# A change to a kernel

A Trainium2 kernel in Tile for eight cores. Each change is traced through the code before it is run; then its result is given, and at the end why.

## The inputs

From the reference program:

~~~python
kernel_name = 'mk_seq_postln_d1_jaxref_r8_f08679'
~~~

The reference program's inputs, by name, type and shape, before any split over the cores:

~~~text
L0_attn_x: bfloat16 [16, 512, 128]
L0_attn_W_kv: bfloat16 [128, 32]
L0_attn_g_kv: bfloat16 [32]
L0_attn_W_kdec: bfloat16 [32, 128]
L0_attn_W_vdec: bfloat16 [32, 128]
L0_attn_W_q: bfloat16 [128, 64]
L0_attn_W_qdec: bfloat16 [64, 128]
L0_attn_W_krope: bfloat16 [128, 512]
L0_attn_W_qrope: bfloat16 [64, 512]
L0_attn_W_o: bfloat16 [128, 128]
L0_ffn_router_w: bfloat16 [16, 128]
L0_ffn_correction_bias: bfloat16 [16]
L0_ffn_gate_w: bfloat16 [16, 128, 32]
L0_ffn_up_w: bfloat16 [16, 128, 32]
L0_ffn_down_w: bfloat16 [16, 32, 128]
L0_ffn_shared_gate_w: bfloat16 [256, 128]
L0_ffn_shared_up_w: bfloat16 [256, 128]
L0_ffn_shared_down_w: bfloat16 [128, 256]
~~~

## The kernel

This version passes the check below. Lines that stand in the diff are not repeated here, as marked.

~~~python
import numpy as np
import concourse.bass as bass
from concourse import mybir
dt = mybir.dt
AF = mybir.ActivationFunctionType
ALU = mybir.AluOpType
AX = mybir.AxisListType
BF = dt.bfloat16
F32 = dt.float32
def input_shard_spec():
    return {"L0_attn_x": (("core_a", "core_b", "hbm"), None, None)}
def _consts():
    inv_freq = 1.0 / 10000.0 ** (np.arange(0, 32, 2, dtype=np.float32) / 32)
    t = np.arange(512, dtype=np.float32)
    fr = np.outer(t, inv_freq).astype(np.float32)
    cos, sin = np.cos(fr).T, np.sin(fr).T
    cs = np.zeros((128, 2, 512), np.float32)
    for p in range(128):
        d = p % 32
        cs[p, 0] = cos[d % 16]
        cs[p, 1] = -sin[d] if d < 16 else sin[d - 16]
    gm = np.zeros((128, 4), np.float32)
    for p in range(128):
        gm[p, (p % 32) // 8] = 1.0
    ee = np.zeros((16, 512), np.float32)
    for e in range(16):
        ee[e, 32 * e:32 * e + 32] = 1.0
    return cs, gm, ee
def kernel(tc, ins, outs):
    nc = tc.nc
    I = {k.replace("L0_attn_", "").replace("L0_ffn_", "f_"): v for k, v in ins.items()}
    out = outs[0]
    cs_np, gm_np, ee_np = _consts()
    import ml_dtypes
    bf = ml_dtypes.bfloat16
    ident_d = nc.inline_tensor(np.eye(128).astype(bf), name="c_ident")
    cs_d = nc.inline_tensor(cs_np.astype(bf), name="c_cs")
    gm_d = nc.inline_tensor(gm_np.astype(np.float32), name="c_gm")
    ee_d = nc.inline_tensor(ee_np.astype(bf), name="c_ee")
    SCALE = float(1.0 / np.sqrt(np.float32(40.0)))
    with (
        tc.sbuf_pool(name="w", bufs=1) as wp,
# ... lines 43 to 50 stand in the diff
        xt = wp.tile([128, 8, 128], BF, name="xt")
        xv = I["x"].rearrange("b (j p) c -> p (b j) c", p=128)
        nc.sync.dma_start(out=xt[:, 0:4, :], in_=xv[:, 0:4, :])
        wkr = wp.tile([128, 512], BF, name="wkr")
        nc.scalar.dma_start(out=wkr[:], in_=I["W_krope"][:, :])
        wq2 = wp.tile([128, 2, 64], BF, name="wq2")
        nc.gpsimd.dma_start(out=wq2[:, 0, :], in_=I["W_q"][:, :])
        nc.gpsimd.dma_start(out=wq2[:, 1, :], in_=I["W_q"][:, :])
        wqr = wp.tile([128, 512], BF, name="wqr")
        nc.scalar.dma_start(out=wqr[0:64, :], in_=I["W_qrope"][:, :])
        wqr_t = wp.tile([128, 512], BF, name="wqr_t")
        nc.gpsimd.dma_start(out=wqr_t[64:128, :], in_=I["W_qrope"][:, :])
        cs = wp.tile([128, 2, 512], BF, name="cs")
        nc.sync.dma_start(out=cs[:], in_=cs_d[:, :, :])
        wkv = wp.tile([128, 32], BF, name="wkv")
        nc.sync.dma_start(out=wkv[:], in_=I["W_kv"][:, :])
        wkd0 = wp.tile([32, 128], BF, name="wkd0")
        nc.sync.dma_start(out=wkd0[:], in_=I["W_kdec"][:, :])
        wvd0 = wp.tile([32, 128], BF, name="wvd0")
        nc.sync.dma_start(out=wvd0[:], in_=I["W_vdec"][:, :])
        gkv = wp.tile([32, 1], BF, name="gkv")
        nc.sync.dma_start(out=gkv[:], in_=I["g_kv"][:].unsqueeze(1))
        wqd = wp.tile([64, 128], BF, name="wqd")
        nc.sync.dma_start(out=wqd[:], in_=I["W_qdec"][:, :])
        gm = wp.tile([128, 4], F32, name="gm")
        nc.sync.dma_start(out=gm[:], in_=gm_d[:, :])
        nc.sync.dma_start(out=xt[:, 4:8, :], in_=xv[:, 4:8, :])
        wo = wp.tile([128, 128], BF, name="wo")
        nc.sync.dma_start(out=wo[:], in_=I["W_o"][:, :])
        rw0 = wp.tile([16, 128], BF, name="rw0")
        nc.sync.dma_start(out=rw0[:], in_=I["f_router_w"][:, :])
        cbias0 = wp.tile([128, 16], BF, name="cbias0")
        nc.sync.dma_start(out=cbias0[:], in_=I["f_correction_bias"][:].partition_broadcast(128))
        G = wp.tile([128, 768], BF, name="G")
        U = wp.tile([128, 768], BF, name="U")
        nc.sync.dma_start(out=G[:, 0:512].rearrange("c (e h) -> c e h", e=16), in_=I["f_gate_w"].rearrange("e c h -> c e h"))
        nc.sync.dma_start(out=U[:, 0:512].rearrange("c (e h) -> c e h", e=16), in_=I["f_up_w"].rearrange("e c h -> c e h"))
        D0 = wp.tile([128, 4, 128], BF, name="D0")
        nc.sync.dma_start(out=D0[:], in_=I["f_down_w"].rearrange("(t e) h c -> (e h) t c", t=4))
        sgw = wp.tile([128, 2, 128], BF, name="sgw")
        nc.sync.dma_start(out=sgw[:], in_=I["f_shared_gate_w"].rearrange("(t p) c -> p t c", p=128))
        suw = wp.tile([128, 2, 128], BF, name="suw")
        nc.sync.dma_start(out=suw[:], in_=I["f_shared_up_w"].rearrange("(t p) c -> p t c", p=128))
        sdw = wp.tile([128, 256], BF, name="sdw")
        nc.sync.dma_start(out=sdw[:], in_=I["f_shared_down_w"][:, :])
        ee = wp.tile([16, 512], BF, name="ee")
        nc.sync.dma_start(out=ee[:], in_=ee_d[:, :])
        wkrt = wp.tile([128, 512], BF, name="wkrt")
        kv_ = wkr[:].rearrange("c (h f d) -> c h f d", f=2, d=16)
        ko_ = wkrt[:].rearrange("c (h f d) -> c h f d", f=2, d=16)
        nc.gpsimd.tensor_copy(out=ko_[:, :, 0, :], in_=kv_[:, :, 1, :])
        nc.gpsimd.tensor_copy(out=ko_[:, :, 1, :], in_=kv_[:, :, 0, :])
        qv_ = wqr_t[64:128, :].rearrange("c (h f d) -> c h f d", f=2, d=16)
        qo_ = wqr[64:128, :].rearrange("c (h f d) -> c h f d", f=2, d=16)
        nc.gpsimd.tensor_copy(out=qo_[:, :, 0, :], in_=qv_[:, :, 1, :])
        nc.gpsimd.tensor_copy(out=qo_[:, :, 1, :], in_=qv_[:, :, 0, :])
        gkf = wp.tile([32, 1], F32, name="gkf")
        nc.vector.tensor_copy(out=gkf[:], in_=gkv[:])
        wkd = wp.tile([32, 128], BF, name="wkd")
        nc.vector.tensor_scalar(
            out=wkd[:].rearrange("r (q g c) -> r q g c", q=4, g=4),
            in0=wkd0[:].rearrange("r (g q c) -> r q g c", q=4, g=4),
            scalar1=gkf[:], scalar2=None, op0=ALU.mult)
        wvd = wp.tile([32, 128], BF, name="wvd")
        nc.vector.tensor_scalar(out=wvd[:], in0=wvd0[:], scalar1=gkf[:], scalar2=None, op0=ALU.mult)
        wqd2 = wp.tile([64, 128], BF, name="wqd2")
        nc.vector.tensor_copy(out=wqd2[:].rearrange("r (q g c) -> r q g c", q=4, g=4),
                              in_=wqd[:].rearrange("r (g q c) -> r q g c", q=4, g=4))
        mhalf = wp.tile([128, 4], F32, name="mhalf")
        nc.gpsimd.memset(mhalf[:], -0.5)
        V = wp.tile([128, 8, 16, 9], BF, name="V")
        nc.gpsimd.memset(V[:, :, :, 8:9], 1.0)
        xT = ap_.tile([128, 1024], BF, name="xT")
        Kr = ap_.tile([128, 2, 4, 512], BF, name="Kr")
        Qr = ap_.tile([128, 2, 4, 512], BF, name="Qr")
        Kc = ap_.tile([128, 2, 512], BF, name="Kc")
        Qc = ap_.tile([128, 2, 4, 512], BF, name="Qc")
        qcT = ap_.tile([128, 2, 512], BF, name="qcT")
        kvn = ap_.tile([32, 2, 512], BF, name="kvn")
# ... lines 130 to 241 stand in the diff
            mv = tp.tile([128, 2], F32, name="mv", bufs=4)
            nc.vector.bn_aggr(out=mv[:], in_=st[:])
# ... lines 244 to 277 stand in the diff
            nc.vector.tensor_tensor(out=sb[:], in0=sc[:], in1=cbias[:].unsqueeze(1).broadcast_to([128, NT, 16]), op=ALU.add)
            v = sb[:].rearrange("p t (g a b) -> p (t g) a b", g=4, a=2)
            hi = tp.tile([128, NT * 4, 2], F32, name="hi")
            lo = tp.tile([128, NT * 4, 2], F32, name="lo")
            nc.vector.tensor_tensor(out=hi[:], in0=v[:, :, :, 0], in1=v[:, :, :, 1], op=ALU.max)
            nc.vector.tensor_tensor(out=lo[:], in0=v[:, :, :, 0], in1=v[:, :, :, 1], op=ALU.min)
            m1 = tp.tile([128, NT * 4], F32, name="m1")
            m2 = tp.tile([128, NT * 4], F32, name="m2")
            m3 = tp.tile([128, NT * 4], F32, name="m3")
            nc.vector.tensor_tensor(out=m1[:], in0=hi[:, :, 0], in1=hi[:, :, 1], op=ALU.max)
# ... lines 288 to 295 stand in the diff
            g8 = tp.tile([128, NT, 8], F32, name="g8")
            for i in range(NT):
                nc.vector.max(out=t8[:, i, :], in_=gs[:, i, :])
            nc.vector.memset(t8[:, :, 2:8], 3e38)
            for i in range(NT):
                nc.vector.match_replace(out=g8[:, i, :], in_to_replace=t8[:, i, :], in_values=gs[:, i, :], imm_value=-2e38)
            gb = tp.tile([128, NT, 4], F32, name="gb")
            nc.vector.tensor_scalar(out=gb[:], in0=g8[:, :, 0:4], scalar1=-2e38, scalar2=-1e30, op0=ALU.not_equal, op1=ALU.mult)
# ... lines 304 to 309 stand in the diff
            nc.vector.memset(e8[:, :, 4:8], 3e38)
            er = tp.tile([128, NT, 16], F32, name="er")
            for i in range(NT):
                nc.vector.match_replace(out=er[:, i, :], in_to_replace=e8[:, i, :], in_values=mk[:, i, :], imm_value=-2e38)
            ws = tp.tile([128, NT, 16], F32, name="ws")
            nc.vector.scalar_tensor_tensor(out=ws[:], in0=er[:], scalar=-2e38, in1=sc[:], op0=ALU.is_equal, op1=ALU.mult)
            wsum = tp.tile([128, NT], F32, name="wsum")
            nc.vector.tensor_reduce(out=wsum[:], in_=ws[:], axis=AX.X, op=ALU.add)
            nc.vector.tensor_scalar(out=wsum[:], in0=wsum[:], scalar1=1e-20, scalar2=None, op0=ALU.add)
# ... lines 319 to 383 stand in the diff
            cc.remote_dma_broadcast_einops(every[:], Y[:].rearrange("p t c -> p (t c)"), remote_sem=recv, repeat="R p f -> S p R f")
            cc.wait_inc(recv, 16, acquire=[every[:]])
        ov = out.rearrange("(r b) (j p) c -> p (r b j) c", r=8, p=128)
        nc.sync.dma_start(out=ov[:, 0:32, :], in_=every[:, 0:4, :].rearrange("p r (t c) -> p (r t) c", t=8))
        nc.scalar.dma_start(out=ov[:, 32:64, :], in_=every[:, 4:8, :].rearrange("p r (t c) -> p (r t) c", t=8))
~~~

## The check

Each version is built for the chip and then run in the instruction-level simulator with its race detector on. The run must end, and the outputs must be finite and agree with the reference within bounds. A version can fail by a data race, a semaphore race, a deadlock, NaN or inf, wrong values, a read of memory that it has not written, or a refusal by the build. The simulator fills memory that was never written with NaN and refuses most reads of bytes that still belong to an earlier tile. Tile gives a tile its slot at its first write; tiles of one tag take their slots in the order in which the code first writes them, while other ready work may be reordered; a deadlock over slots is found when the kernel is built.

## Change 1, to the kernel above

~~~diff
--- before.py
+++ after.py
@@ -43,8 +43,8 @@
         tc.sbuf_pool(name="act", bufs=1) as ap_,
         tc.sbuf_pool(name="tmp", bufs=2) as tp,
         tc.psum_pool(name="ps_s", bufs=1) as ps_s,
-        tc.psum_pool(name="ps_o", bufs=1) as ps_o,
-        tc.psum_pool(name="ps_w", bufs=3) as ps_w,
+        tc.psum_pool(name="ps_w", bufs=2) as ps_w,
+        tc.manual_schedule(),
     ):
         ident = wp.tile([128, 128], BF, name="ident")
         nc.sync.dma_start(out=ident[:], in_=ident_d[:, :])
@@ -130,112 +130,130 @@
         R = ap_.tile([128, 8, 16], F32, name="R")
         x1T = ap_.tile([128, 8, 128], BF, name="x1T")
         Y = ap_.tile([128, 8, 128], BF, name="Y")
+        S = ps_s.tile([128, 4, 512], F32, name="S")
+        OB = ps_s.tile([128, 2, 256], F32, name="OB")
+        SM = ps_s.tile([128, 4, 128], F32, name="SM")
+        sm_no = [0]
         def work(dtype=F32, n=512):
             return ps_w.tile([128, n], dtype, name="wk", tag="wk")
+        def small():
+            i = sm_no[0] % 4
+            sm_no[0] += 1
+            return SM[:, i, :]
+        def small_bf():
+            return small().bitcast(BF)
         def project(b):
             t0 = work(BF)
             for j in range(4):
                 nc.tensor.transpose(t0[:, 128 * j:128 * j + 128], xt[:, 4 * b + j, :], ident[:])
             xTb = xT[:, 512 * b:512 * b + 512]
-            nc.scalar.copy(out=xTb, in_=t0[:])
+            nc.scalar.copy(out=xTb[:, 0:256], in_=t0[:, 0:256])
+            nc.vector.tensor_copy(out=xTb[:, 256:512], in_=t0[:, 256:512])
+            yield 0.3
             p = work()
             nc.tensor.matmul(p[:], lhsT=wq2[:].rearrange("c a b -> c (a b)"), rhs=xTb, start=True, stop=True)
             nc.scalar.copy(out=qcT[:, b, :], in_=p[:])
-            p = work()
+            sp = small()
             for j in range(4):
-                nc.tensor.matmul(p[:, 32 * j:32 * j + 32], lhsT=xTb[:, 128 * j:128 * j + 128], rhs=wkv[:], start=True, stop=True)
-            kvp = p[:, 0:128]
+                nc.tensor.matmul(sp[:, 32 * j:32 * j + 32], lhsT=xTb[:, 128 * j:128 * j + 128], rhs=wkv[:], start=True, stop=True)
+            kvr = tp.tile([128, 4, 32], F32, name="kvr")
+            nc.vector.tensor_copy(out=kvr[:].rearrange("p j r -> p (j r)"), in_=sp)
+            yield 0.2
             sq = tp.tile([128, 4, 32], F32, name="sq")
-            nc.scalar.activation(out=sq[:].rearrange("p j r -> p (j r)"), in_=kvp, func=AF.Square)
+            nc.vector.tensor_tensor(out=sq[:], in0=kvr[:], in1=kvr[:], op=ALU.mult)
             ss = tp.tile([128, 4], F32, name="ss")
             nc.vector.tensor_reduce(out=ss[:], in_=sq[:], axis=AX.X, op=ALU.add)
             nc.vector.tensor_scalar(out=ss[:], in0=ss[:], scalar1=1.0 / 32.0, scalar2=1e-6, op0=ALU.mult, op1=ALU.add)
             rs = tp.tile([128, 4], F32, name="rs")
             nc.gpsimd.tensor_tensor(out=rs[:], in0=ss[:], in1=mhalf[:], op=ALU.pow)
+            yield 0.5
             kvt = tp.tile([128, 4, 32], BF, name="kvt")
-            nc.vector.tensor_tensor(out=kvt[:], in0=kvp.rearrange("p (j r) -> p j r", j=4), in1=rs[:].unsqueeze(2).broadcast_to([128, 4, 32]), op=ALU.mult)
+            nc.vector.tensor_tensor(out=kvt[:], in0=kvr[:], in1=rs[:].unsqueeze(2).broadcast_to([128, 4, 32]), op=ALU.mult)
+            yield 0.2
             p2 = work(BF)
             for j in range(4):
                 nc.tensor.transpose(p2[0:32, 128 * j:128 * j + 128], kvt[:, j, :], ident[:])
             nc.scalar.copy(out=kvn[:, b, :], in_=p2[0:32, :])
-        def content(b):
-            p = work()
-            nc.tensor.matmul(p[:], lhsT=wkd[:], rhs=kvn[:, b, :], start=True, stop=True)
-            nc.scalar.copy(out=Kc[:, b, :], in_=p[:])
+            yield 0.0
             p = work()
             nc.tensor.matmul(p[:], lhsT=wqd2[:], rhs=qcT[0:64, b, :], start=True, stop=True)
             qc0 = tp.tile([128, 512], BF, name="qc0")
             nc.scalar.copy(out=qc0[:], in_=p[:])
+            yield 0.0
+            p = work()
+            nc.tensor.matmul(p[:], lhsT=wkd[:], rhs=kvn[:, b, :], start=True, stop=True)
+            nc.scalar.copy(out=Kc[:, b, :], in_=p[:])
             for g in range(4):
                 nc.vector.tensor_scalar(out=Qc[:, b, g, :], in0=qc0[:], scalar1=gm[:, g:g + 1], scalar2=None, op0=ALU.mult)
+            yield 1.0
             p = work()
             for j in range(4):
                 nc.tensor.matmul(p[:, 128 * j:128 * j + 128], lhsT=kvn[:, b, 128 * j:128 * j + 128], rhs=wvd[:], start=True, stop=True)
             nc.scalar.copy(out=V[:, 4 * b:4 * b + 4, :, 0:8], in_=p[:].rearrange("p (j h d) -> p j h d", j=4, h=16))
-        def rope(b, g, isq):
-            pa, pb = work(), work()
+            yield 0.0
+        def rope_pe(b, g, c, isq):
+            p = work()
+            pv = p[:].rearrange("p (a t) -> p a t", a=2)
+            ts = slice(256 * c, 256 * c + 256)
+            gs_ = slice(128 * g, 128 * g + 128)
             if isq:
-                nc.tensor.matmul(pa[:], lhsT=wqr[0:64, 128 * g:128 * g + 128], rhs=qcT[0:64, b, :], start=True, stop=True)
-                nc.tensor.matmul(pb[:], lhsT=wqr[64:128, 128 * g:128 * g + 128], rhs=qcT[64:128, b, :], start=True, stop=True)
+                nc.tensor.matmul(pv[:, 0, :], lhsT=wqr[0:64, gs_], rhs=qcT[0:64, b, ts], start=True, stop=True)
+                nc.tensor.matmul(pv[:, 1, :], lhsT=wqr[64:128, gs_], rhs=qcT[64:128, b, ts], start=True, stop=True)
             else:
-                xTb = xT[:, 512 * b:512 * b + 512]
-                nc.tensor.matmul(pa[:], lhsT=wkr[:, 128 * g:128 * g + 128], rhs=xTb, start=True, stop=True)
-                nc.tensor.matmul(pb[:], lhsT=wkrt[:, 128 * g:128 * g + 128], rhs=xTb, start=True, stop=True)
-            t1 = tp.tile([128, 2, 512], BF, name="ropet", bufs=3)
-            nc.vector.tensor_tensor(out=t1[:, 0, :], in0=pa[:], in1=cs[:, 0, :], op=ALU.mult)
-            nc.vector.tensor_tensor(out=t1[:, 1, :], in0=pb[:], in1=cs[:, 1, :], op=ALU.mult)
-            dst = (Qr if isq else Kr)[:, b, g, :]
-            nc.gpsimd.tensor_tensor(out=dst, in0=t1[:, 0, :], in1=t1[:, 1, :], op=ALU.add)
-        S = ps_s.tile([128, 4, 512], F32, name="S")
-        unit_no = [0]
-        def attn_tile(b, J):
-            T = 4 * b + J
-            o = ps_o.tile([128, 16, 9], F32, name="o")
+                xTb = xT[:, 512 * b + 256 * c:512 * b + 256 * c + 256]
+                nc.tensor.matmul(pv[:, 0, :], lhsT=wkr[:, gs_], rhs=xTb, start=True, stop=True)
+                nc.tensor.matmul(pv[:, 1, :], lhsT=wkrt[:, gs_], rhs=xTb, start=True, stop=True)
+            return pv
+        rope_done = set()
+        def rope_stream(pieces):
+            nxt = rope_pe(*pieces[0])
+            for i, (b, g, c, isq) in enumerate(pieces):
+                pv = nxt
+                ts = slice(256 * c, 256 * c + 256)
+                if i + 1 < len(pieces):
+                    nxt = rope_pe(*pieces[i + 1])
+                t1 = tp.tile([128, 2, 256], BF, name="ropet", bufs=3)
+                nc.vector.tensor_tensor(out=t1[:], in0=pv, in1=cs[:, :, ts], op=ALU.mult)
+                dst = (Qr if isq else Kr)[:, b, g, ts]
+                nc.gpsimd.tensor_tensor(out=dst, in0=t1[:, 0, :], in1=t1[:, 1, :], op=ALU.add)
+                rope_done.add((b, g, c, isq))
+                yield 0.6
+        def scores(un):
+            b, J, kb, gp, u = un
             qs = slice(128 * J, 128 * J + 128)
-            nmm = 0
-            for kb in range(J + 1):
-                ks = slice(128 * kb, 128 * kb + 128)
-                for gp in range(2):
-                    u = unit_no[0] % 2
-                    unit_no[0] += 1
-                    Sv = S[:, :, 256 * u:256 * u + 256]
-                    for gg in range(2):
-                        g = 2 * gp + gg
-                        for qd in range(4):
-                            r = slice(32 * qd, 32 * qd + 32)
-                            nc.tensor.matmul(Sv[:, qd, 128 * gg:128 * gg + 128], lhsT=Kr[r, b, g, ks], rhs=Qr[r, b, g, qs],
-                                             start=(gg == 0), stop=False, skip_group_check=True, tile_position=(32 * qd, 0))
-                    for qd in range(4):
-                        r = slice(32 * qd, 32 * qd + 32)
-                        nc.tensor.matmul(Sv[:, qd, :], lhsT=Kc[r, b, ks], rhs=Qc[r, b, 2 * gp:2 * gp + 2, qs],
-                                         start=False, stop=True, skip_group_check=True, tile_position=(32 * qd, 0))
-                    P = tp.tile([128, 4, 2, 128], BF, name="P", bufs=4)
-                    nc.scalar.activation(out=P[:].rearrange("p q g t -> p q (g t)"), in_=Sv, func=AF.Exp, scale=SCALE)
-                    if kb == J:
-                        Pf = P[:].rearrange("p q g t -> p (q g) t")
-                        nc.gpsimd.affine_select(out=Pf, in_=Pf, pattern=[[0, 8], [1, 128]], compare_op=ALU.is_ge,
-                                                fill=0.0, base=0, channel_multiplier=-1)
-                    for gg in range(2):
-                        for qd in range(4):
-                            h = 4 * (2 * gp + gg) + qd
-                            nc.tensor.matmul(o[:, h, :], lhsT=P[:, qd, gg, :], rhs=V[:, 4 * b + kb, h, :],
-                                             start=(nmm == 0), stop=(nmm == 16 * (J + 1) - 1), skip_group_check=True)
-                            nmm += 1
-            nc.vector.reciprocal(out=R[:, T, :], in_=o[:, :, 8])
-            on = tp.tile([128, 16, 8], BF, name="on")
-            nc.vector.tensor_tensor(out=on[:], in0=o[:, :, 0:8], in1=R[:, T, :].unsqueeze(2).broadcast_to([128, 16, 8]), op=ALU.mult)
-            pt = work(BF, 128)
-            nc.tensor.transpose(pt[:, 0:128], on[:].rearrange("p h d -> p (h d)"), ident[:])
-            oT = tp.tile([128, 128], BF, name="oT")
-            nc.vector.tensor_copy(out=oT[:], in_=pt[:, 0:128])
-            r1 = work(F32, 128)
-            nc.tensor.matmul(r1[:, 0:128], lhsT=xT[:, 128 * T:128 * T + 128], rhs=ident[:], start=True, stop=False)
-            nc.tensor.matmul(r1[:, 0:128], lhsT=oT[:], rhs=wo[:], start=False, stop=True)
-            x1 = tp.tile([128, 128], BF, name="x1")
-            layernorm(x1[:], r1[:, 0:128])
-            pt2 = work(BF, 128)
-            nc.tensor.transpose(pt2[:, 0:128], x1[:], ident[:])
-            nc.vector.tensor_copy(out=x1T[:, T, :], in_=pt2[:, 0:128])
+            ks = slice(128 * kb, 128 * kb + 128)
+            Sv = S[:, :, 256 * (u % 2):256 * (u % 2) + 256]
+            for gg in range(2):
+                g = 2 * gp + gg
+                for qd in range(4):
+                    r = slice(32 * qd, 32 * qd + 32)
+                    nc.tensor.matmul(Sv[:, qd, 128 * gg:128 * gg + 128], lhsT=Kr[r, b, g, ks], rhs=Qr[r, b, g, qs],
+                                     start=(gg == 0), stop=False, skip_group_check=True, tile_position=(32 * qd, 0))
+            for qd in range(4):
+                r = slice(32 * qd, 32 * qd + 32)
+                nc.tensor.matmul(Sv[:, qd, :], lhsT=Kc[r, b, ks], rhs=Qc[r, b, 2 * gp:2 * gp + 2, qs],
+                                 start=False, stop=True, skip_group_check=True, tile_position=(32 * qd, 0))
+        Ps = {}
+        def expo(un):
+            b, J, kb, gp, u = un
+            Sv = S[:, :, 256 * (u % 2):256 * (u % 2) + 256]
+            P = tp.tile([128, 4, 2, 128], BF, name="P", bufs=5)
+            Ps[u] = P
+            nc.scalar.activation(out=P[:].rearrange("p q g t -> p q (g t)"), in_=Sv, func=AF.Exp, scale=SCALE)
+            if kb == J:
+                Pf = P[:].rearrange("p q g t -> p (q g) t")
+                nc.gpsimd.affine_select(out=Pf, in_=Pf, pattern=[[0, 8], [1, 128]], compare_op=ALU.is_ge,
+                                        fill=0.0, base=0, channel_multiplier=-1)
+        def pv(un, slot):
+            b, J, kb, gp, u = un
+            P = Ps.pop(u)
+            o = OB[:, slot % 2, 0:144].rearrange("p (h e) -> p h e", e=9)
+            for gg in range(2):
+                for qd in range(4):
+                    h = 4 * (2 * gp + gg) + qd
+                    nc.tensor.matmul(o[:, h, :], lhsT=P[:, qd, gg, :], rhs=V[:, 4 * b + kb, h, :],
+                                     start=(kb == 0 and gp == 0 and gg == 0 and qd == 0),
+                                     stop=(kb == J and gp == 1 and gg == 1 and qd == 3), skip_group_check=True)
         def layernorm(dst, src):
             st = tp.tile([128, 6], F32, name="st", bufs=4)
             nc.vector.bn_stats(out=st[:], in_=src)
@@ -244,34 +262,65 @@
             rstd = tp.tile([128, 1], F32, name="rstd", bufs=4)
             nc.vector.tensor_scalar(out=rstd[:], in0=mv[:, 1:2], scalar1=1e-5, scalar2=None, op0=ALU.add)
             nc.gpsimd.tensor_tensor(out=rstd[:], in0=rstd[:], in1=mhalf[:, 0:1], op=ALU.pow)
+            yield 0.4
             nc.vector.tensor_scalar(out=dst, in0=src, scalar1=mv[:, 0:1], scalar2=rstd[:], op0=ALU.subtract, op1=ALU.mult)
+        def finish(T, slot):
+            o = OB[:, slot % 2, 0:144].rearrange("p (h e) -> p h e", e=9)
+            nc.vector.reciprocal(out=R[:, slot, :], in_=o[:, :, 8])
+            on = tp.tile([128, 16, 8], BF, name="on")
+            nc.vector.tensor_tensor(out=on[:], in0=o[:, :, 0:8], in1=R[:, slot, :].unsqueeze(2).broadcast_to([128, 16, 8]), op=ALU.mult)
+            yield 0.4
+            pt = small_bf()
+            nc.tensor.transpose(pt[:, 0:128], on[:].rearrange("p h d -> p (h d)"), ident[:])
+            oT = tp.tile([128, 128], BF, name="oT")
+            nc.scalar.copy(out=oT[:], in_=pt[:, 0:128])
+            yield 0.0
+            r1 = small()
+            nc.tensor.matmul(r1, lhsT=xT[:, 128 * T:128 * T + 128], rhs=ident[:], start=True, stop=False)
+            nc.tensor.matmul(r1, lhsT=oT[:], rhs=wo[:], start=False, stop=True)
+            x1 = tp.tile([128, 128], BF, name="x1")
+            yield 0.0
+            yield from layernorm(x1[:], r1)
+            yield 0.2
+            pt2 = small_bf()
+            nc.tensor.transpose(pt2[:, 0:128], x1[:], ident[:])
+            nc.scalar.copy(out=x1T[:, slot, :], in_=pt2[:, 0:128])
+            yield 0.0
         D = wp.tile([128, 6, 128], BF, name="D")
         rwT = wp.tile([128, 16], BF, name="rwT")
         cbias = wp.tile([128, 16], F32, name="cbias")
         def ffn_prep():
             nc.vector.tensor_copy(out=cbias[:], in_=cbias0[:])
-            nc.gpsimd.tensor_scalar(out=D[:, 0:4, :], in0=D0[:], scalar1=0.5, scalar2=None, op0=ALU.mult)
+            nc.gpsimd.tensor_scalar(out=D[:, 0:4, :], in0=D0[:], scalar1=1.0, scalar2=None, op0=ALU.mult)
             p = work(BF)
             for t in range(2):
                 nc.tensor.transpose(p[:, 128 * t:128 * t + 128], sgw[:, t, :], ident[:])
                 nc.tensor.transpose(p[:, 256 + 128 * t:256 + 128 * t + 128], suw[:, t, :], ident[:])
             nc.vector.tensor_copy(out=G[:, 512:768], in_=p[:, 0:256])
             nc.vector.tensor_copy(out=U[:, 512:768], in_=p[:, 256:512])
+            yield 0.7
             p = work(BF)
             for t in range(2):
                 nc.tensor.transpose(p[:, 128 * t:128 * t + 128], sdw[:, 128 * t:128 * t + 128], ident[:])
             nc.tensor.transpose(p[:, 256:272], rw0[:], ident[0:16, 0:16])
-            nc.vector.tensor_scalar(out=D[:, 4:6, :], in0=p[:, 0:256].rearrange("p (t c) -> p t c", t=2), scalar1=0.5, scalar2=None, op0=ALU.mult)
+            nc.vector.tensor_scalar(out=D[:, 4:6, :], in0=p[:, 0:256].rearrange("p (t c) -> p t c", t=2), scalar1=1.0, scalar2=None, op0=ALU.mult)
             nc.vector.tensor_copy(out=rwT[:], in_=p[:, 256:272])
+            yield 0.5
         NT = 2
-        def ffn(T0):
-            n = NT * 128
-            xin = x1T[:, T0:T0 + NT, :].rearrange("c t k -> c (t k)")
-            pl = work(F32, 128)
-            for i in range(NT):
-                nc.tensor.matmul(pl[:, 16 * i:16 * i + 16], lhsT=x1T[:, T0 + i, :], rhs=rwT[:], start=True, stop=True)
+        n = NT * 128
+        gs2 = [ap_.tile([128, NT, 8], F32, name="gsA%d" % i) for i in range(2)]
+        for q in gs2:
+            nc.vector.memset(q[:], -1e30)
+        t82 = [ap_.tile([128, NT, 8], F32, name="t8A%d" % i) for i in range(2)]
+        def ffn(s0, par):
+            direct = s0 >= 4
+            xin = x1T[:, s0:s0 + NT, :].rearrange("c t k -> c (t k)")
+            pl = small()
+            for i in range(NT):
+                nc.tensor.matmul(pl[:, 16 * i:16 * i + 16], lhsT=x1T[:, s0 + i, :], rhs=rwT[:], start=True, stop=True)
             th = tp.tile([128, NT, 16], F32, name="th")
             nc.scalar.activation(out=th[:].rearrange("p t e -> p (t e)"), in_=pl[:, 0:16 * NT], func=AF.Tanh, scale=0.5)
+            yield 0.0
             sc = tp.tile([128, NT, 16], F32, name="sc")
             nc.vector.tensor_scalar(out=sc[:], in0=th[:], scalar1=0.5, scalar2=0.5, op0=ALU.mult, op1=ALU.add)
             sb = tp.tile([128, NT, 16], F32, name="sb")
@@ -288,8 +337,8 @@
             nc.vector.tensor_tensor(out=m2[:], in0=hi[:, :, 0], in1=hi[:, :, 1], op=ALU.min)
             nc.vector.tensor_tensor(out=m3[:], in0=lo[:, :, 0], in1=lo[:, :, 1], op=ALU.max)
             nc.vector.tensor_tensor(out=m2[:], in0=m2[:], in1=m3[:], op=ALU.max)
-            gs = tp.tile([128, NT, 8], F32, name="gs")
-            nc.vector.memset(gs[:], -1e30)
+            yield 0.7
+            gs = gs2[par]
             nc.vector.tensor_tensor(out=gs[:, :, 0:4], in0=m1[:].rearrange("p (t g) -> p t g", g=4),
                                     in1=m2[:].rearrange("p (t g) -> p t g", g=4), op=ALU.add)
             t8 = tp.tile([128, NT, 8], F32, name="t8")
@@ -304,6 +353,7 @@
             mk = tp.tile([128, NT, 16], F32, name="mk")
             nc.vector.tensor_tensor(out=mk[:].rearrange("p t (g e) -> p t g e", g=4), in0=sb[:].rearrange("p t (g e) -> p t g e", g=4),
                                     in1=gb[:].unsqueeze(3).broadcast_to([128, NT, 4, 4]), op=ALU.add)
+            yield 0.7
             e8 = tp.tile([128, NT, 8], F32, name="e8")
             for i in range(NT):
                 nc.vector.max(out=e8[:, i, :], in_=mk[:, i, :])
@@ -319,65 +369,177 @@
             nc.vector.reciprocal(out=wsum[:], in_=wsum[:])
             comb = tp.tile([128, NT, 16], BF, name="comb")
             nc.vector.tensor_tensor(out=comb[:], in0=ws[:], in1=wsum[:].unsqueeze(2).broadcast_to([128, NT, 16]), op=ALU.mult)
-            pcT = work(BF)
+            yield 0.8
+            pcT = small_bf()
             for i in range(NT):
                 nc.tensor.transpose(pcT[0:16, 128 * i:128 * i + 128], comb[:, i, :], ident[:])
             combT = tp.tile([16, n], BF, name="combT")
-            nc.vector.tensor_copy(out=combT[:], in_=pcT[0:16, 0:n])
+            nc.scalar.copy(out=combT[:], in_=pcT[0:16, 0:n])
+            yield 0.0
             hT = tp.tile([128, 6, n], BF, name="hT")
-            for ch in range(3):
-                pg, pu = work(), work()
+            for ch in (2, 0, 1):
+                ta = tp.tile([128, 2, n], BF, name="ta")
+                hv = hT[:, 2 * ch:2 * ch + 2, :]
+                w = tp.tile([128, 2, n], BF, name="wgu")[:] if not (direct and ch == 2) else hv
                 for k in range(2):
                     t = 2 * ch + k
-                    nc.tensor.matmul(pg[:, n * k:n * k + n], lhsT=G[:, 128 * t:128 * t + 128], rhs=xin, start=True, stop=True)
-                    nc.tensor.matmul(pu[:, n * k:n * k + n], lhsT=U[:, 128 * t:128 * t + 128], rhs=xin, start=True, stop=True)
-                ta = tp.tile([128, 512], BF, name="ta")
-                nc.scalar.activation(out=ta[:], in_=pg[:], func=AF.Tanh, scale=0.5)
-                gu = tp.tile([128, 512], BF, name="gu")
-                gsb = tp.tile([128, 512], BF, name="gsb")
-                nc.vector.scalar_tensor_tensor(out=gsb[:], in0=ta[:], scalar=1.0, in1=pg[:], op0=ALU.add, op1=ALU.mult)
-                hv = hT[:, 2 * ch:2 * ch + 2, :].rearrange("p k n -> p (k n)")
+                    p = work()
+                    nc.tensor.matmul(p[:, 0:n], lhsT=G[:, 128 * t:128 * t + 128], rhs=xin, start=True, stop=True)
+                    nc.tensor.matmul(p[:, n:2 * n], lhsT=U[:, 128 * t:128 * t + 128], rhs=xin, start=True, stop=True)
+                    if direct:
+                        nc.scalar.activation(out=ta[:, k, :], in_=p[:, 0:n], func=AF.Silu)
+                        nc.vector.tensor_tensor(out=w[:, k, :], in0=ta[:, k, :], in1=p[:, n:2 * n], op=ALU.mult)
+                    else:
+                        nc.scalar.activation(out=ta[:, k, :], in_=p[:, 0:n], func=AF.Tanh, scale=0.5)
+                        us = tp.tile([128, n], BF, name="us", bufs=3)
+                        nc.scalar.copy(out=us[:], in_=p[:, n:2 * n])
+                        nc.vector.tensor_tensor(out=w[:, k, :], in0=p[:, 0:n], in1=us[:], op=ALU.mult)
+                    yield 0.35
+                if not direct:
+                    t1p = tp.tile([128, 2, n], BF, name="t1p")
+                    nc.vector.tensor_scalar(out=t1p[:], in0=ta[:], scalar1=0.5, scalar2=0.5, op0=ALU.mult, op1=ALU.add)
+                    z = tp.tile([128, 2, n], BF, name="z")
+                    nc.gpsimd.tensor_tensor(out=(hv if ch == 2 else z[:]), in0=t1p[:], in1=w, op=ALU.mult)
+                    w = z[:]
+                elif ch == 2:
+                    pass
                 if ch < 2:
-                    nc.vector.tensor_tensor(out=gu[:], in0=gsb[:], in1=pu[:], op=ALU.mult)
                     pc = work()
                     for k in range(2):
                         t = 2 * ch + k
                         nc.tensor.matmul(pc[:, n * k:n * k + n], lhsT=ee[:, 128 * t:128 * t + 128], rhs=combT[:], start=True, stop=True)
-                    nc.vector.tensor_tensor(out=hv, in0=gu[:], in1=pc[:], op=ALU.mult)
+                    yield 0.2
+                    nc.vector.tensor_tensor(out=hv, in0=w, in1=pc[:].rearrange("p (k n) -> p k n", k=2), op=ALU.mult)
+                    yield 0.6
+            for i in range(NT):
+                pd = small()
+                nc.tensor.matmul(pd, lhsT=x1T[:, s0 + i, :], rhs=ident[:], start=True, stop=False)
+                for t in range(6):
+                    nc.tensor.matmul(pd, lhsT=hT[:, t, 128 * i:128 * i + 128], rhs=D[:, t, :], start=False, stop=(t == 5))
+                yield 0.0
+                yield from layernorm(Y[:, order[s0 + i], :], pd)
+                yield 0.2
+        tiles = [(0, 3), (1, 3), (0, 2), (1, 2), (0, 1), (1, 1), (0, 0), (1, 0)]
+        order = [4 * b + J for b, J in tiles]
+        units = []
+        last_of = {}
+        for slot, (b, J) in enumerate(tiles):
+            for kb in range(J + 1):
+                for gp in range(2):
+                    units.append((b, J, kb, gp, len(units)))
+            last_of[len(units) - 1] = slot
+        def needs(un):
+            b, J, kb, gp, u = un
+            return {(b, g, kb // 2, False) for g in (2 * gp, 2 * gp + 1)} | {(b, g, J // 2, True) for g in (2 * gp, 2 * gp + 1)}
+        pieces = []
+        for un in units:
+            for x in sorted(needs(un), key=lambda x: (x[1], x[3])):
+                if x not in pieces:
+                    pieces.append(x)
+        def drain(gen):
+            for _ in gen:
+                pass
+        g0 = project(0)
+        for _ in range(2):
+            next(g0)
+        ropes = rope_stream(pieces)
+        alive = [g0, ropes]
+        while any(x is not None for x in alive):
+            for i, g in enumerate(alive):
+                if g is None:
+                    continue
+                try:
+                    next(g)
+                except StopIteration:
+                    alive[i] = None
+            if alive[0] is None and needs(units[0]) <= rope_done:
+                break
+        bg = [project(1), ffn_prep()]
+        setup1 = bg[0]
+        chains = []
+        finished = {}
+        ffn_of = {}
+        def step(gen):
+            try:
+                return next(gen)
+            except StopIteration:
+                return None
+        BUD = 0.9
+        rope_alive = True
+        setup_alive = True
+        N = len(units)
+        slots_done = set()
+        scores(units[0])
+        for i in range(N + 2):
+            if i < N:
+                expo(units[i])
+            if i + 1 < N:
+                un = units[i + 1]
+                while not needs(un) <= rope_done:
+                    next(ropes)
+                if un[0] == 1 and setup_alive:
+                    drain(setup1)
+                    setup_alive = False
+                scores(un)
+            if i >= 2:
+                un = units[i - 2]
+                for slot in range(8):
+                    if last_of.get(un[4]) == slot:
+                        break
                 else:
-                    nc.vector.tensor_tensor(out=hv, in0=gsb[:], in1=pu[:], op=ALU.mult)
-            for i in range(NT):
-                pd = work(F32, 128)
-                nc.tensor.matmul(pd[:, 0:128], lhsT=x1T[:, T0 + i, :], rhs=ident[:], start=True, stop=False)
-                for t in range(6):
-                    nc.tensor.matmul(pd[:, 0:128], lhsT=hT[:, t, 128 * i:128 * i + 128], rhs=D[:, t, :], start=False, stop=(t == 5))
-                layernorm(Y[:, T0 + i, :], pd[:, 0:128])
-        project(0)
-        content(0)
-        for g in range(4):
-            rope(0, g, False)
-            rope(0, g, True)
-        attn_tile(0, 0)
-        project(1)
-        content(1)
-        ffn_prep()
-        attn_tile(0, 1)
-        for g in range(2):
-            rope(1, g, False)
-            rope(1, g, True)
-        attn_tile(0, 2)
-        for g in range(2, 4):
-            rope(1, g, False)
-            rope(1, g, True)
-        ffn(0)
-        attn_tile(0, 3)
-        attn_tile(1, 3)
-        ffn(2)
-        attn_tile(1, 2)
-        attn_tile(1, 1)
-        ffn(6)
-        attn_tile(1, 0)
-        ffn(4)
+                    slot = None
+                cur = tiles.index((un[0], un[1]))
+                pv(un, cur)
+                if slot is not None:
+                    f = finish(order[slot], slot)
+                    chains.append(f)
+                    finished[slot] = f
+            spent = 0.0
+            nxt = []
+            done_now = []
+            for g in chains:
+                r = step(g)
+                if r is None:
+                    done_now.append(g)
+                else:
+                    spent += r
+            for g in done_now:
+                chains.remove(g)
+                for sl, f in finished.items():
+                    if f is g:
+                        slots_done.add(sl)
+                        p0 = sl // 2
+                        if 2 * p0 in slots_done and 2 * p0 + 1 in slots_done:
+                            chains.append(ffn(2 * p0, p0 % 2))
+            while spent < BUD and (rope_alive or bg):
+                if rope_alive and len(rope_done) < 24 + max(0, i - 16):
+                    r = step(ropes)
+                    if r is None:
+                        rope_alive = False
+                        continue
+                    spent += r
+                    if not bg:
+                        continue
+                if bg:
+                    r = step(bg[0])
+                    if r is None:
+                        if bg[0] is setup1:
+                            setup_alive = False
+                        bg.pop(0)
+                        continue
+                    spent += r
+                else:
+                    break
+        while chains:
+            for g in list(chains):
+                if step(g) is None:
+                    chains.remove(g)
+                    for sl, f in finished.items():
+                        if f is g:
+                            slots_done.add(sl)
+                            p0 = sl // 2
+                            if 2 * p0 in slots_done and 2 * p0 + 1 in slots_done:
+                                chains.append(ffn(2 * p0, p0 % 2))
         every = ap_.tile([128, 8, 1024], BF, name="every")
         with tc.collective(replica_groups=[list(range(8))], shared_outs=[every[:]], sems=1) as cc:
             (recv,) = cc.sems
~~~

### Trace

1. Hunks in order.
   - Pools: `ps_o` goes, `ps_w` falls from 3 to 2 buffers, `tc.manual_schedule()` is added.
   - Setup and attention: `S` (4 banks) stays a fixed PSUM tile, and `OB`, `SM` become fixed PSUM tiles. `project` becomes a generator. `rope` becomes `rope_pe`/`rope_stream` with both products in one `wk` tile. `attn_tile` splits into `scores`, `expo`, `pv`.
   - `layernorm`, `finish`, `ffn_prep` become generators. `D` is scaled by 1.0 instead of 0.5. `x1T` is indexed by slot.
   - Router: `gs` moves to `gs2[par]`, and yields are added.
   - FFN: `pcT`, `pl`, `pd` come from `small()`. The gate uses Silu for `s0 >= 4`. A driver loop over 40 units replaces the fixed call list.

2. PSUM space. `S` is 4·512·4 = 8192 B, 4 banks. `OB` is 2·256·4 = 2048 B, 1 bank. `SM` is 4·128·4 = 2048 B, 1 bank. `wk` takes 2 banks. The total is 8 of 8, so it fits.

3. Accumulation in `OB`. Do the two halves, which share one bank, spoil each other's bits? Start is set only at `kb == 0 and gp == 0 and gg == 0 and qd == 0`, and `pv` is issued slot after slot, so slot 1's start (unit 8) follows slot 0's last product (unit 7). The Trainium skill's PSUM page says `first_mm` clears bits and not data, so slot 0's sums stay readable. Other heads of the new slot find clear bits and overwrite. Closed.

4. Accumulation in `S` and `SM`. In `S` each `qd` writes its own bank, so the four row tiles never share one; gg 0 starts, gg 1 overwrites cleared bits, and `Kc` adds. In `SM` the groups `r1` (2 matmuls) and `pd` (7 matmuls) have no yield inside. Closed.

5. Is b=1 rope read before `project(1)` writes? Pieces 0–11 are b=0 and 12–23 are b=1. Project 0 has eight yields; two run first, and seven rounds finish it, with pieces 0–6 done and piece 7 issued. Trip i=0 forces piece 7, then runs piece 8 (0.6) and project step 1 (0.3, which writes `xT`). In floating point 0.6+0.3 is just under 0.9, so piece 9 and project step 2 (`qcT`) also run. Piece 12's matmuls come at i=2, after both writes. `V` for b=1 is written at about i=4, before unit 8. Closed.

6. Can `small()` reuse a slot before its reader? Finish chains start at i = 9, 17, 23, 29, 33, 37, 39, 41, and make calls at +1, +2 (`r1`, read at +4) and +5. FFN chains start at 24, 36, 44, 48, and call at +0, +4, +15 and +18, with `pd` read two trips later. The tightest place is slot 6's `r1` at trip 41: calls at 42 are ffn 0's `pd`, slot 5's `pt2` and slot 7's `pt`. At 43 slot 6 reads first, since its chain stands ahead, and then slot 7's `r1` takes the same quarter. ffn 0's `pd` from 42 is read at 44, first in the list, after three later calls. Closed by chain order.

7. `wk` slots. The stream holds `nxt` over a yield, and `pc` is held over one too. Ropes are forced complete by about i=32, and ffn 0's first `pc` is at 33. Two `pc` meet at trip 57 and both are read at 58, with no third allocation between. Closed.

8. `hT` has two slots. ffn(2) reads its last at trip 54, ffn(4) writes first at 49, ffn(6) writes first at 53. Does the write at 53 block what frees it? The `pd` matmuls at 54 are on PE, and their inputs and `SM` readers precede the blocked Vector write. At PE the intervening `pc` and `p` have free `wk` slots. By engine queues the cycle does not close. How the manual schedule allots is not shown, so a small risk remains.

9. Arithmetic. Non-direct: `t1p` = 0.5·tanh+0.5, times `w` = g·u, equals silu(g)·u. Direct: Silu(g)·u. Old: (tanh+1)·g·u with D halved. They agree. `order[s0 + i]` restores the tile for `Y`, and `xT` uses T. `gs2` columns 4:8 keep -1e30 from the memset. Closed.

10. The rope's PSUM use. Old: `pa, pb = work(), work()`, two banks. New: `p = work()`, `pv = p[:].rearrange("p (a t) -> p a t", a=2)`, so `pv[:, 0, :]` is bytes 0–1023 and `pv[:, 1, :]` bytes 1024–2047 of one bank. For `isq`:
   `lhsT=wqr[0:64, gs_], rhs=qcT[0:64, b, ts]`
   `lhsT=wqr[64:128, gs_], rhs=qcT[64:128, b, ts]`
   The first contracts on rows 0–63, the second on rows 64–127: two disjoint row tiles, with 128 output partitions each. Does anything keep them apart? Both are PE instructions issued back to back with disjoint bytes and nothing between. Queue order is all they have. The Trainium skill's TensorE page says MATMULs of differing row groups run concurrently, about 4 ns apart. Its PSUM page says different row tiles may not access one bank at the same time, that software must synchronize them, and that two such writes raise `PSUM_COLLISION`. With 256 columns each, they overlap. The K branch uses full 128-row operands and is not affected.

11. First occurrence: piece 1 is Q g0 c1 for b=0, issued in the first `rope_stream` step; all 16 Q pieces repeat it. The other mixed case, `rw0` (16 rows) beside 128-row transposes in one bank, has overlapping rows, not disjoint ones. `S` keeps one bank per row tile.

12. Forecast. Step 10 is met on every schedule, at the second rope piece, before any output. Step 8 is only possible. The expected failure is a PSUM bank conflict between the two Q rope matmuls, reported as a race.

Verdict before the run: it fails with a data race (chance of passing: 18 in 100).

### Result

The version failed with a data race.

~~~text
concourse.bass_interp.WorkerRaceCondition: Worker process crashed during simulation: 1 (exit code 1), 2 (exit code 1), 3 (exit code 1), 4 (exit code 1), 5 (exit code 1), 6 (exit code 1), 7 (exit code 1), 8 (exit code 1)
Worker 1 raised bass_rust.PsumBankConflict: PSUM bank conflict (core 0): PE WRITE(wk_224) and the earlier PE WRITE(wk_224) both use PSUM bank 7, partitions 0-31, and nothing orders them: the earlier instruction is PE instruction #24 and engine PE is only synchronized with PE instructions through #10. PSUM collision: two Tensor Engine matmuls from different row tiles (stationary operands at SBUF partitions 0 and 64, tiling mode 64x128) write the same PSUM bank quadrant (partitions 0-127 and 0-127) without ordering. The PE array runs different row tiles of one tiling mode concurrently; on trn2 t [cut]
Prior Instruction I-225 :  PE Matmult wait:S[Activation_88]>=2 out=[dt.float32@wk_224_set:[[512, 128], [1, 256]]] in=[dt.bfloat16@qcT_181_set+256:[[1024, 64], [1, 256]], dt.bfloat16@wqr_120_set:[[512, 64], [1, 128]]] start_tensor_calc=True stop_tensor_calc=True tile_size=(64, 128) tile_position=(0, 0) ldweights=False  layer=timed_kernel
Current Instruction I-226 :  PE Matmult out=[dt.float32@wk_224_set+256:[[512, 128], [1, 256]]] in=[dt.bfloat16@qcT_181_set+65792:[[1024, 64], [1, 256]], dt.bfloat16@wqr_120_set+32768:[[512, 64], [1, 128]]] start_tensor_calc=True stop_tensor_calc=True tile_size=(64, 128) tile_position=(64, 0) ldweights=False  update:S[PE_88]+=2 layer=timed_kernel
Prior Instruction Traceback:
File "kernel.py", line 452, in kernel
next(g)
File "kernel.py", line 214, in rope_stream
nxt = rope_pe(*pieces[i + 1])
File "kernel.py", line 200, in rope_pe
nc.tensor.matmul(pv[:, 0, :], lhsT=wqr[0:64, gs_], rhs=qcT[0:64, b, ts], start=True, stop=True)
~~~

## Trying a fix

Step 10 found this: I-225 and I-226 are its two Q matmuls, stationary at partitions 0 and 64, mode 64x128, both in wk_224, bank 7. The one-bank packing in `rope_pe` set it off. A repair must put both in one row tile; a second bank would strain two `wk` buffers.

~~~diff
--- before.py
+++ after.py
@@ -60,5 +60,4 @@
         nc.scalar.dma_start(out=wqr[0:64, :], in_=I["W_qrope"][:, :])
         wqr_t = wp.tile([128, 512], BF, name="wqr_t")
-        nc.gpsimd.dma_start(out=wqr_t[64:128, :], in_=I["W_qrope"][:, :])
         cs = wp.tile([128, 2, 512], BF, name="cs")
         nc.sync.dma_start(out=cs[:], in_=cs_d[:, :, :])
@@ -101,6 +100,6 @@
         nc.gpsimd.tensor_copy(out=ko_[:, :, 0, :], in_=kv_[:, :, 1, :])
         nc.gpsimd.tensor_copy(out=ko_[:, :, 1, :], in_=kv_[:, :, 0, :])
-        qv_ = wqr_t[64:128, :].rearrange("c (h f d) -> c h f d", f=2, d=16)
-        qo_ = wqr[64:128, :].rearrange("c (h f d) -> c h f d", f=2, d=16)
+        qv_ = wqr[0:64, :].rearrange("c (h f d) -> c h f d", f=2, d=16)
+        qo_ = wqr_t[0:64, :].rearrange("c (h f d) -> c h f d", f=2, d=16)
         nc.gpsimd.tensor_copy(out=qo_[:, :, 0, :], in_=qv_[:, :, 1, :])
         nc.gpsimd.tensor_copy(out=qo_[:, :, 1, :], in_=qv_[:, :, 0, :])
@@ -199,5 +198,5 @@
             if isq:
                 nc.tensor.matmul(pv[:, 0, :], lhsT=wqr[0:64, gs_], rhs=qcT[0:64, b, ts], start=True, stop=True)
-                nc.tensor.matmul(pv[:, 1, :], lhsT=wqr[64:128, gs_], rhs=qcT[64:128, b, ts], start=True, stop=True)
+                nc.tensor.matmul(pv[:, 1, :], lhsT=wqr_t[0:64, gs_], rhs=qcT[0:64, b, ts], start=True, stop=True)
             else:
                 xTb = xT[:, 512 * b + 256 * c:512 * b + 256 * c + 256]
~~~

Both Q matmuls now contract on partitions 0 to 63, so they share one row tile and queue order suffices. `wqr_t` holds the same swapped weights and `qcT` the same duplicated rows, so values stay. No tile is added. The build already passed its slot check. What remains is what the first fault hid: the `SM` quarters, and the bounds on the values. Chance of passing: 84 in 100.

The patched version passed the check.

The pass confirms that, with both Q products read from partitions 0 to 63, the conflict is gone and the values hold; the patched version was not run on a chip. The patch cures the fault. It gives up the overlap of the two row tiles and leaves rows 64 to 127 of `qcT` written but unread. "A repair must put both in one row tile" is too strong: a bank for each product, as before the change, also separates them.

## Why change 1 failed

The deciding rule stands on the PSUM page of the Trainium skill: different row tiles may not write one bank at the same time, and software has to keep them apart. Disjoint columns do not help. Before the change `pa, pb = work(), work()` gave each product its own bank. A chip is harmed too: that page measured error 1004 at four or more fp32 columns per matmul, and here each writes 256.

The trace in hindsight. Step 10 decided it, and step 11 names the traced piece: the second rope piece, Q g0 c1 for b=0, which the traceback reaches through `pieces[i + 1]`. `needs` takes the Q half as J // 2; per b that is 4 groups times 2 halves, so 16 Q pieces carry the fault, as step 11 counts. The patched version leaves the allocation and order of use of `S`, `OB`, `SM`, `hT` and `wk` as change 1 had them. It was built and ran to the end, so the slot doubt of step 8 came to nothing under this check.

To carry over. When two matmuls whose operands start at different SBUF partitions, with fewer than 128 rows each, are moved into one PSUM tile, check whether they are different row tiles of one tiling mode writing the same PSUM bank quadrant; disjoint columns and PE queue order do not separate them.
